# Finer pacing of the indirect gathers: tick counts, per-step gather budget and the tensor engine's pace increments

A Trainium2 kernel in raw Bass, reviewed for correctness before it was run.

## The reference

~~~python
import numpy as np
import jax
import jax.numpy as jnp
def _softmax(x, axis=-1):
    return jax.nn.softmax(x, axis=axis)
def _gelu(x):
    return jax.nn.gelu(x, approximate=True)
def _silu(x):
    return jax.nn.silu(x)
def _sigmoid(x):
    return jax.nn.sigmoid(x)
def _layernorm(x, axis=-1, eps=1e-05):
    m = jnp.mean(x, axis=axis, keepdims=True)
    v = jnp.var(x, axis=axis, keepdims=True)
    return (x - m) / jnp.sqrt(v + eps)
def _scatter_add(tgt, idx, src, axis=0):
    return tgt.at[idx].add(src)
def _segment_sum(src, seg, n):
    return jax.ops.segment_sum(src, seg, n)
kernel_name = 'mk_dlrm_tower_d1_rec_r8_00488c'
def setup_inputs(seed: int=0):
    np.random.seed(seed)
    _w = jnp.asarray
    def _rec_inputs():
        import jax
        import jax.numpy as jnp
        _tk = jax.random.key(seed)
        ids = jnp.stack([jax.random.randint(jax.random.fold_in(_tk, 200 + f), (2048,), 0, v, jnp.int32) for f, v in enumerate([12500, 1000, 12500, 1000, 125000, 1000, 1000, 1000, 1000, 1000, 12500, 1000, 12500, 1000, 12500, 1250, 1250, 12500, 1250, 1000, 12500, 1000, 12500, 1250, 12500, 1000])], axis=1)
        tbl_0 = 0.05 * jax.random.normal(jax.random.fold_in(_tk, 500 + 0), (12500, 128), jnp.float32)
        tbl_1 = 0.05 * jax.random.normal(jax.random.fold_in(_tk, 500 + 1), (1000, 128), jnp.float32)
        tbl_2 = 0.05 * jax.random.normal(jax.random.fold_in(_tk, 500 + 2), (12500, 128), jnp.float32)
        tbl_3 = 0.05 * jax.random.normal(jax.random.fold_in(_tk, 500 + 3), (1000, 128), jnp.float32)
        tbl_4 = 0.05 * jax.random.normal(jax.random.fold_in(_tk, 500 + 4), (125000, 128), jnp.float32)
        tbl_5 = 0.05 * jax.random.normal(jax.random.fold_in(_tk, 500 + 5), (1000, 128), jnp.float32)
        tbl_6 = 0.05 * jax.random.normal(jax.random.fold_in(_tk, 500 + 6), (1000, 128), jnp.float32)
        tbl_7 = 0.05 * jax.random.normal(jax.random.fold_in(_tk, 500 + 7), (1000, 128), jnp.float32)
        tbl_8 = 0.05 * jax.random.normal(jax.random.fold_in(_tk, 500 + 8), (1000, 128), jnp.float32)
        tbl_9 = 0.05 * jax.random.normal(jax.random.fold_in(_tk, 500 + 9), (1000, 128), jnp.float32)
        tbl_10 = 0.05 * jax.random.normal(jax.random.fold_in(_tk, 500 + 10), (12500, 128), jnp.float32)
        tbl_11 = 0.05 * jax.random.normal(jax.random.fold_in(_tk, 500 + 11), (1000, 128), jnp.float32)
        tbl_12 = 0.05 * jax.random.normal(jax.random.fold_in(_tk, 500 + 12), (12500, 128), jnp.float32)
        tbl_13 = 0.05 * jax.random.normal(jax.random.fold_in(_tk, 500 + 13), (1000, 128), jnp.float32)
        tbl_14 = 0.05 * jax.random.normal(jax.random.fold_in(_tk, 500 + 14), (12500, 128), jnp.float32)
        tbl_15 = 0.05 * jax.random.normal(jax.random.fold_in(_tk, 500 + 15), (1250, 128), jnp.float32)
        tbl_16 = 0.05 * jax.random.normal(jax.random.fold_in(_tk, 500 + 16), (1250, 128), jnp.float32)
        tbl_17 = 0.05 * jax.random.normal(jax.random.fold_in(_tk, 500 + 17), (12500, 128), jnp.float32)
        tbl_18 = 0.05 * jax.random.normal(jax.random.fold_in(_tk, 500 + 18), (1250, 128), jnp.float32)
        tbl_19 = 0.05 * jax.random.normal(jax.random.fold_in(_tk, 500 + 19), (1000, 128), jnp.float32)
        tbl_20 = 0.05 * jax.random.normal(jax.random.fold_in(_tk, 500 + 20), (12500, 128), jnp.float32)
        tbl_21 = 0.05 * jax.random.normal(jax.random.fold_in(_tk, 500 + 21), (1000, 128), jnp.float32)
        tbl_22 = 0.05 * jax.random.normal(jax.random.fold_in(_tk, 500 + 22), (12500, 128), jnp.float32)
        tbl_23 = 0.05 * jax.random.normal(jax.random.fold_in(_tk, 500 + 23), (1250, 128), jnp.float32)
        tbl_24 = 0.05 * jax.random.normal(jax.random.fold_in(_tk, 500 + 24), (12500, 128), jnp.float32)
        tbl_25 = 0.05 * jax.random.normal(jax.random.fold_in(_tk, 500 + 25), (1000, 128), jnp.float32)
        _rk = jax.random.fold_in(_tk, 7)
        r_dense_features = -0.000520686 + 1.00062 * jax.random.normal(jax.random.fold_in(_rk, 101), (2048, 128), jnp.float32)
        W_top1 = 0.0405887 * jax.random.normal(jax.random.fold_in(_tk, 801), (607, 512), jnp.float32)
        W_top2 = 0.0441942 * jax.random.normal(jax.random.fold_in(_tk, 802), (512, 256), jnp.float32)
        W_top3 = 0.0625 * jax.random.normal(jax.random.fold_in(_tk, 803), (256, 1), jnp.float32)
        b_top1 = jnp.zeros((512,), jnp.float32)
        b_top2 = jnp.zeros((256,), jnp.float32)
        return (r_dense_features, ids, tbl_0, tbl_1, tbl_2, tbl_3, tbl_4, tbl_5, tbl_6, tbl_7, tbl_8, tbl_9, tbl_10, tbl_11, tbl_12, tbl_13, tbl_14, tbl_15, tbl_16, tbl_17, tbl_18, tbl_19, tbl_20, tbl_21, tbl_22, tbl_23, tbl_24, tbl_25, W_top1, b_top1, W_top2, b_top2, W_top3)
    r_dense_features, ids, tbl_0, tbl_1, tbl_2, tbl_3, tbl_4, tbl_5, tbl_6, tbl_7, tbl_8, tbl_9, tbl_10, tbl_11, tbl_12, tbl_13, tbl_14, tbl_15, tbl_16, tbl_17, tbl_18, tbl_19, tbl_20, tbl_21, tbl_22, tbl_23, tbl_24, tbl_25, W_top1, b_top1, W_top2, b_top2, W_top3 = _rec_inputs()
    def _L0_rec_setup():
        import jax, jax.numpy as jnp
        import numpy as np
        NUM_SPARSE = 26
        EMBED_DIM = 128
        BATCH = 2048
        key = jax.random.key(seed)
        k1, k2 = jax.random.split(key)
        dense_features = jax.random.normal(k1, (BATCH, EMBED_DIM), dtype=jnp.float32)
        sparse_features = jax.random.normal(k2, (BATCH, NUM_SPARSE, EMBED_DIM), dtype=jnp.float32)
        return {'dense_features': dense_features, 'sparse_features': sparse_features}
    _L0_rec_all = _L0_rec_setup()
    _L0_rec_in = {k: v for k, v in _L0_rec_all.items() if k in ()}
    del _L0_rec_all
    return {'r_dense_features': r_dense_features, 'ids': ids, 'tbl_0': tbl_0, 'tbl_1': tbl_1, 'tbl_2': tbl_2, 'tbl_3': tbl_3, 'tbl_4': tbl_4, 'tbl_5': tbl_5, 'tbl_6': tbl_6, 'tbl_7': tbl_7, 'tbl_8': tbl_8, 'tbl_9': tbl_9, 'tbl_10': tbl_10, 'tbl_11': tbl_11, 'tbl_12': tbl_12, 'tbl_13': tbl_13, 'tbl_14': tbl_14, 'tbl_15': tbl_15, 'tbl_16': tbl_16, 'tbl_17': tbl_17, 'tbl_18': tbl_18, 'tbl_19': tbl_19, 'tbl_20': tbl_20, 'tbl_21': tbl_21, 'tbl_22': tbl_22, 'tbl_23': tbl_23, 'tbl_24': tbl_24, 'tbl_25': tbl_25, 'W_top1': W_top1, 'b_top1': b_top1, 'W_top2': W_top2, 'b_top2': b_top2, 'W_top3': W_top3}
def reference(r_dense_features, ids, tbl_0, tbl_1, tbl_2, tbl_3, tbl_4, tbl_5, tbl_6, tbl_7, tbl_8, tbl_9, tbl_10, tbl_11, tbl_12, tbl_13, tbl_14, tbl_15, tbl_16, tbl_17, tbl_18, tbl_19, tbl_20, tbl_21, tbl_22, tbl_23, tbl_24, tbl_25, W_top1, b_top1, W_top2, b_top2, W_top3):
    import jax
    import jax.numpy as jnp
    def _L0_rec_ref(dense_features, sparse_features):
        import jax, jax.numpy as jnp
        import numpy as np
        NUM_SPARSE = 26
        EMBED_DIM = 128
        BATCH = 2048
        F = NUM_SPARSE + 1
        combined = jnp.concatenate([dense_features[:, None, :], sparse_features], axis=1)
        interactions = jnp.einsum('bfd,bgd->bfg', combined, combined)
        iu, ju = jnp.triu_indices(F, k=1)
        interactions_flat = interactions[:, iu, ju]
        return jnp.concatenate([dense_features, interactions_flat], axis=1)
    e = jnp.stack([tbl_0[ids[:, 0]], tbl_1[ids[:, 1]], tbl_2[ids[:, 2]], tbl_3[ids[:, 3]], tbl_4[ids[:, 4]], tbl_5[ids[:, 5]], tbl_6[ids[:, 6]], tbl_7[ids[:, 7]], tbl_8[ids[:, 8]], tbl_9[ids[:, 9]], tbl_10[ids[:, 10]], tbl_11[ids[:, 11]], tbl_12[ids[:, 12]], tbl_13[ids[:, 13]], tbl_14[ids[:, 14]], tbl_15[ids[:, 15]], tbl_16[ids[:, 16]], tbl_17[ids[:, 17]], tbl_18[ids[:, 18]], tbl_19[ids[:, 19]], tbl_20[ids[:, 20]], tbl_21[ids[:, 21]], tbl_22[ids[:, 22]], tbl_23[ids[:, 23]], tbl_24[ids[:, 24]], tbl_25[ids[:, 25]]], axis=1)
    z = _L0_rec_ref(r_dense_features, e)
    z = z.reshape(z.shape[0], -1)
    h = jnp.concatenate([z, r_dense_features], axis=1)
    h = jnp.maximum(h @ W_top1 + b_top1, 0.0)
    h = jnp.maximum(h @ W_top2 + b_top2, 0.0)
    y = h @ W_top3
    return y
_drawn_inputs = setup_inputs
def setup_inputs(seed=0):
    import zlib
    import numpy as np
    out = dict(_drawn_inputs(seed))
    spreads = {'b_top1': (0.0, 0.1), 'b_top2': (0.0, 0.1)}
    factors = {}
    for name, (base, spread) in spreads.items():
        noise = np.random.default_rng([zlib.crc32(name.encode()), seed]).standard_normal(out[name].shape)
        drawn = base * np.exp(spread * noise) if base else spread * noise
        out[name] = jnp.asarray(drawn.astype(out[name].dtype))
    for name, factor in factors.items():
        out[name] = (out[name] * factor).astype(out[name].dtype)
    return out
~~~

## The kernel before

This version passed the check below.

Parts that the change does not touch are left out, as marked.

~~~python
from contextlib import ExitStack
import concourse.bass as bass
from concourse import mybir
F32 = mybir.dt.float32
F32R = mybir.dt.float32r
I32 = mybir.dt.int32
ALU = mybir.AluOpType
ACT = mybir.ActivationFunctionType
P = 128
QUAD = 32
PER = P // QUAD
TILES = 2
BANK = 512
NUM_TABLES = 26
SELECTED = [1, 3, 5, 6, 7, 8, 9, 11, 13, 19]
GATHERED = [f for f in range(NUM_TABLES) if f not in SELECTED]
def dlrm_kernel(nc: bass.Bass, dense, gathered_ids, selected_ids, tables, W1_dense, W1_pairs, b1, W2, W3_b2, out):
    B, D = dense.shape
    NT = len(tables)
    F = NT + 1
    H1 = W1_dense.shape[1]
    PAIRS = F * (F - 1) // 2
    MACRO = TILES * P
    NM = B // MACRO
    KP = W1_pairs.shape[0]
    KC = PAIRS // KP
    N1, N2 = H1 // P, W3_b2.shape[1] // 2
    H2 = N2 * P
    GROUPS = MACRO // PER
    first_pair = [f * F - f * (f + 1) // 2 for f in range(F)]
    assert D == P and F <= QUAD and 2 * F >= 2 * QUAD - 10 and MACRO <= BANK and (N1, N2) == (4, 2)
    NS = len(SELECTED)
    NG = len(GATHERED)
    SROWS = tables[SELECTED[0]].shape[0]
    VC = 8
    VK = SROWS // VC
    assert all(tables[f].shape[0] == SROWS for f in SELECTED) and VK * VC == SROWS and VK <= P
    EVEN = VK // 16 * 16
    TABLE_PARTS = (slice(0, EVEN), slice(EVEN, VK))
    HALF = VC // 2
    HOTS = 2
    IDS = 5
    assert NS % IDS == 0 and NS % 2 == 0
    PARTS = ("hi", "lo")
    slots = list(range(1 + NG))
    groups = [slots[i:i + 4] for i in range(0, 1 + NG, 4)]
    NGR = len(groups)
    UNIT_BANKS = 2
    PER_BANK = 4
    UNIT = UNIT_BANKS * PER_BANK
    UNITS = P // PER // UNIT
    SW = PER * F
    EARLY = 2
    X_ORDER = ([("rows", 0, 2), ("table", 0), ("rows", 0, 3), ("table", 1), ("rows", 0, 4), ("table", 2),
                ("rows", 1, 0), ("table", 3), ("rows", 1, 1), ("table", 4), ("rows", 1, 2), ("table", 5),
                ("rows", 1, 3), ("rows", 1, 4)] + [("table", j) for j in range(6, NS)]
               + [("next rows", 0, g) for g in range(EARLY)])
    X_USES = len(X_ORDER)
    assert X_USES % 2 == 0 and X_USES == 2 * NGR + NS and NGR == 5
    def is_last(m):
        return isinstance(m, int) and m == NM - 1
    def x_use(m, *step):
        if step[0] == "rows" and step[1] == 0 and step[2] < EARLY:
            return step[2] - EARLY
        return [use for use in X_ORDER if use[0] != "table" or not is_last(m)].index(step)
    def x_before(m, k, i=None):
        first = NS + EARLY + k
        return m * X_USES + first if i is None else m * (X_USES // 2) + (first + 1 - i) // 2
    def x_bank_of(k):
        return (NS + EARLY + k) % 2
    def start_use(j):
        return j - EARLY - NS
    def x_end(m, t):
        return x_use(m, "rows", t, NGR - 1) + 1
    assert F % 2 == 1 and 2 * GROUPS == P
    pair_banks = [list(range(f, min(f + 8, F - 1), 2)) for f in range(0, F - 1, 8)]
    Q_CHUNK = len(pair_banks)
    Q_H1 = Q_CHUNK + KC
    Q_H2 = Q_H1 + N1
    Q_Y = Q_H2 + N2
    T_USES = Q_Y + 1
    LAST_BANKS = [2, 3, 2, 3, 0, 2, 3, 1, 0, 2, 3, 1, 0, 2]
    assert T_USES % 2 == 0 and T_USES == len(LAST_BANKS)
    def tail_at(m, q):
        if is_last(m):
            i = LAST_BANKS[q]
            return i, LAST_BANKS[:q].count(i) + (m * (T_USES // 2) if i < 2 else 0)
        return q % 2, m * (T_USES // 2) + q // 2
    GATHERS = TILES * NG
    TICKS = 2 * NS + 2 * TILES * UNITS + (KC - 1) + N1 + N2
    SHIFTS = [8, 8, 8, 7, 6, 5, 4, 3]
    WHOLE = 20
    assert len(SHIFTS) == NM
    def ticks_of(m):
        if m < 0:
            return 0
        return TICKS - (m == 0) * (KC - 1 + N1 + N2) - (m == NM - 1) * (2 * NS)
    def pace_of(m, number):
        whole = WHOLE * GATHERS
        place = number * WHOLE + SHIFTS[m] * GATHERS
        now = m - 1 + place // whole
        return sum(ticks_of(k) for k in range(now)) + place % whole * ticks_of(now) // whole
    with ExitStack() as ctx:
        def sb(name, shape, dt=F32):
            return ctx.enter_context(nc.sbuf_tensor(name, shape, dt))
        def ps(name, shape):
            return ctx.enter_context(nc.psum_tensor(name, shape, F32))
        def sem(name):
            return ctx.enter_context(nc.semaphore(name))
        with nc.sbuf_tensor("stage", [P, 2 * N1 * MACRO + 2 * KC * MACRO], F32) as stage:
            pass
        h1 = sb("h1", [P, 2, N1, MACRO], F32R)
        pairs_t = sb("pairs_t", [P, 2, KC, MACRO], F32R)
        ident = sb("ident", [P, P])
        ids_sb = sb("ids_sb", [P, B // P, NG], I32)
        rows = [sb(f"rows{t}", [P, 1 + NG, D]) for t in range(TILES)]
        x = sb("x", [D, MACRO, F])
        dense_t = [sb(f"dense_t_{part}", [D, PER, GROUPS], F32R) for part in PARTS]
        gram = sb("gram", [SW, F - 1, GROUPS])
        pairs_y = sb("pairs", [P, PER, PAIRS])
        pairs = pairs_y[0:GROUPS]
        y = pairs_y[GROUPS:GROUPS + 1, 0, 0:MACRO]
        assert MACRO <= PAIRS
        w1d = [sb(f"w1d_{part}", [P, H1], F32R) for part in PARTS]
        w1p = [sb(f"w1p_{part}", [KP + 1, KC, H1], F32R) for part in PARTS]
        w2 = [sb(f"w2_{part}", [P, N1, H2], F32R) for part in PARTS]
        w3_bias2 = sb("w3_bias2", [P, 2 * N2])
        h2 = sb("h2", [P, N2, MACRO])
        table_hi = [sb(f"table_hi{j}", [VK, VC, D], F32R) for j in range(NS)]
        table_lo = [sb(f"table_lo{j}", [VK, VC, D], F32R) for j in range(NS)]
        picked = sb("picked", [D, NS, MACRO])
        row_i = sb("row_i", [P, VC], I32)
        row_f = sb("row_f", [P, VC])
        ids_all = sb("ids_all", [P, IDS, MACRO], I32)
        hot = [sb(f"hot{i}", [VK, HALF, MACRO], F32R) for i in range(HOTS)]
        RAW = VC * D
        x1_flat = x[:, P:, :].rearrange("d b f -> d (b f)")
        h1_stage = stage[:, 0:2 * N1 * MACRO]
        raw_homes = ([x1_flat[0:VK, i * RAW:(i + 1) * RAW] for i in range(3)]
                     + [stage[0:VK, i * RAW:(i + 1) * RAW] for i in range(3)]
                     + [picked[0:VK].rearrange("d j b -> d (j b)")[:, NS * MACRO - RAW:]])
        RAWS = len(raw_homes)
        table_raw = [home.rearrange("k (c d) -> k c d", c=VC) for home in raw_homes]
        raw_at = [0, 1, 2, 3, 4, 5, 6, 0, 1, 2]
        raw_use = [raw_at[:j].count(raw_at[j]) for j in range(NS)]
        assert len(raw_at) == NS and 3 * RAW <= P * F and RAW == 2 * H1 == N1 * H2
        w1a_raw = h1_stage[:, 0:H1]
        w1b_raw = h1_stage[:, H1:2 * H1]
        w2_raw = h1_stage[:, RAW:2 * RAW].rearrange("p (c n) -> p c n", c=N1)
        w1p_raw = stage[:, 2 * N1 * MACRO:].rearrange("p (c n) -> p c n", c=KC)
        assert 2 * MACRO == H1
        x_ps = [ps(f"x_ps{i}", [P, 4, P]) for i in range(2)]
        gram_ps = [ps(f"gram_ps{i}", [P, UNIT_BANKS, BANK]) for i in range(2)]
        tail_ps = [ps(f"tail_ps{i}", [P, BANK]) for i in range(2)]
        tail_banks = tail_ps + [b[:].rearrange("p a b -> p (a b)") for b in x_ps]
        ids_loaded = [sem("ids_loaded_first"), sem("ids_loaded_rest")]
        dense_loaded = [sem(f"dense_loaded{t}") for t in range(TILES)]
        weights_loaded = sem("weights_loaded")
        raw_loaded = [sem(f"raw_loaded{i}") for i in range(RAWS)]
        loads_begun = sem("loads_begun")
        hi_ready = sem("hi_ready")
        lo_ready = sem("lo_ready")
        ids_all_loaded = [sem(f"ids_all_loaded{i}") for i in range(IDS)]
        iota_ready = sem("iota_ready")
        rows_ready = sem("rows_ready")
        ident_ready = sem("ident_ready")
        ones_ready = sem("ones_ready")
        w_summed = sem("w_summed")
        w_hi_ready = [sem("w_hi_ready_act"), sem("w_hi_ready_dve")]
        w_lo_ready = sem("w_lo_ready")
        gathered = [[sem(f"gathered{t}_{g}") for g in range(NGR)] for t in range(TILES)]
        hot_ready = sem("hot_ready")
        hot_read = sem("hot_read")
        x_filled = sem("x_filled")
        x_moved = [sem(f"x_moved{i}") for i in range(2)]
        joined = [sem(f"joined{t}") for t in range(TILES)]
        dense_hi_kept = sem("dense_hi_kept")
        dense_kept = sem("dense_kept")
        pairs_hi_moved = sem("pairs_hi_moved")
        h1_hi_moved = sem("h1_hi_moved")
        h1_split = sem("h1_split")
        gram_filled = sem("gram_filled")
# ... lines 183 to 186 left out
        last_tail_filled = sem("last_tail_filled")
        paced = sem("paced")
        tail_moved = [sem(f"tail_moved{i}") for i in range(4)]
        stored = sem("stored")
        def x_slots(t, s0, s1):
            return x[:, t * P:(t + 1) * P, s0:s1]
        def tail_done(m, q):
            return (last_tail_filled, q + 1) if is_last(m) else (tail_filled, m * T_USES + (q + 1))
        def wait_tail_moved(eng, m, q):
            i, n = tail_at(m, q)
# ... lines 197 to 202 left out
        def _(sp):
            def load_dense(m, t):
                sp.dma_start(rows[t][:, 0, :], dense[bass.ds((m * TILES + t) * P, P), :]).then_inc(dense_loaded[t], 16)
            def load_ids_all(m, j):
                src = selected_ids[j:j + 1, bass.ds(m * MACRO, MACRO)]
                sp.dma_start(ids_all[:, j % IDS:j % IDS + 1, :],
                             src.partition_broadcast(P)).then_inc(ids_all_loaded[j % IDS], 16)
            def load_weights():
# ... lines 211 to 213 left out
                sp.dma_start(w1b_raw, W1_dense[D:, :]).then_inc(weights_loaded, 16)
                sp.dma_start(w1p_raw[0:KP], W1_pairs.rearrange("k (c n) -> k c n", c=KC)).then_inc(weights_loaded, 16)
                sp.dma_start(w1p_raw[KP:KP + 1, 0, :], b1.rearrange("(a n) -> a n", a=1)).then_inc(weights_loaded, 16)
                sp.dma_start(w2_raw, W2.rearrange("p (c n) -> p c n", c=N1)).then_inc(weights_loaded, 16)
                sp.dma_start(w3_bias2[:], W3_b2).then_inc(weights_loaded, 16)
            def load_ids(t0, t1, loaded):
                sp.dma_start(ids_sb[:, t0:t1, :].rearrange("p t f -> p (t f)"),
                             gathered_ids[:, t0 * NG:t1 * NG]).then_inc(loaded, 16)
            def load_table(j):
                if raw_use[j] > 0:
                    sp.wait_ge(hi_ready, raw_at.index(raw_at[j]) + 1)
                    sp.wait_ge(lo_ready, raw_at.index(raw_at[j]) + 1)
                src = tables[SELECTED[j]].rearrange("(k c) d -> k c d", c=VC)
                for part in TABLE_PARTS:
                    sp.dma_start(table_raw[raw_at[j]][part], src[part]).then_inc(raw_loaded[raw_at[j]], 16)
            load_ids(0, TILES, ids_loaded[0])
            for j in range(RAWS):
                if j < IDS:
                    load_ids_all(0, j)
                load_table(j)
            sp.sem_inc(loads_begun, 1)
            for t in range(TILES):
                load_dense(0, t)
            load_ids(TILES, B // P, ids_loaded[1])
            for j in range(IDS, NS):
                if IDS < j <= IDS + NS - RAWS:
                    load_table(RAWS + j - IDS - 1)
                sp.wait_ge(hot_ready, 2 * (j - IDS + 1))
                load_ids_all(0, j)
            load_weights()
            def next_inputs(m):
                for j in range(IDS):
                    sp.wait_ge(hot_ready, (m - 1) * (2 * NS) + 2 * (j + IDS + 1))
                    load_ids_all(m, j)
                for t in range(TILES):
                    if t == 0:
                        sp.wait_ge(x_filled, x_before(m - 1, x_use(m - 1, "rows", 0, 0) + 1))
                    else:
                        sp.wait_ge(x_filled, x_before(m - 1, x_use(m - 1, "rows", 1, 0) + 1))
                    load_dense(m, t)
                if m >= 3:
                    store(m - 3)
                for j in range(IDS, NS):
                    sp.wait_ge(hot_ready, m * (2 * NS) + 2 * (j - IDS + 1))
                    load_ids_all(m, j)
            def store(m):
                wait_tail_moved(sp, m, Q_Y)
                sp.dma_start(out[bass.ds(m * MACRO, MACRO), :].rearrange("b o -> o b"), y).then_inc(stored, 16)
            for m in range(1, NM):
                next_inputs(m)
            for m in range(NM - 3, NM):
                store(m)
            sp.wait_ge(stored, 16 * NM)
        @block.gpsimd
        def _(pool):
            def gather_group(m, t, g):
                if m > 0:
                    pool.wait_ge(x_filled, x_before(m - 1, x_use(m - 1, "rows", t, g) + 1))
                for slot in groups[g]:
                    if slot > 0:
                        number = t * NG + slot - 1
                        pace = pace_of(m, number)
                        if pace > 0:
                            pool.wait_ge(paced, pace)
                        pool.indirect_dma_start(
                            out=rows[t][:, slot, :], out_offset=None, in_=tables[GATHERED[slot - 1]],
                            in_offset=bass.IndirectOffsetOnAxis(ap=ids_sb[:, m * TILES + t, slot - 1:slot], axis=0)
                        ).then_inc(gathered[t][g], 16)
            pool.iota(row_i[:], pattern=[[1, VC]], base=0, channel_multiplier=VC).then_inc(iota_ready, 1)
            pool.memset(ident[:], 0.0).then_inc(ident_ready, 1)
            pool.wait_ge(ident_ready, 1)
            pool.affine_select(out=ident[:], in_=ident[:], compare_op=ALU.not_equal, fill=1.0, base=0,
                               pattern=[[-1, P]], channel_multiplier=1).then_inc(ident_ready, 1)
            pool.wait_ge(ids_loaded[0], 16)
            pool.wait_ge(loads_begun, 1)
            for m in range(NM):
                if m == 1:
                    pool.wait_ge(ids_loaded[1], 16)
                for t in range(TILES):
                    for g in range(NGR):
                        gather_group(m, t, g)
        @block.tensor
        def _(pe):
            def x_bank(m, k):
                i = x_bank_of(k)
                wait(pe, x_moved[i], x_before(m, k, i))
                return x_ps[i]
            def transposes(m, t, g):
                pe.wait_ge(gathered[t][g], (m + 1) * 16 * sum(slot > 0 for slot in groups[g]))
                if g == 0:
                    pe.wait_ge(dense_loaded[t], (m + 1) * 16)
                bank = x_bank(m, x_use(m, "rows", t, g))
                for j, slot in enumerate(groups[g]):
                    last = pe.transpose(bank[:, j, :], rows[t][:, slot, :], ident[:])
                last.then_inc(x_filled, 1)
            def select(m, j):
                if isinstance(m, int) and m < 0:
                    pe.wait_ge(hi_ready, j + 1)
                    pe.wait_ge(lo_ready, j + 1)
                    bank = x_bank(0, start_use(j))
                else:
                    bank = x_bank(m, x_use(m, "table", j))
                bank = bank[:].rearrange("p a b -> p (a b)")[:, 0:MACRO]
                for c in range(VC):
                    if c % HALF == 0:
                        pe.wait_ge(hot_ready, (m + 1) * (2 * NS) + (2 * j + c // HALF + 1))
                    v = hot[c // HALF][:, c % HALF, :]
                    first = pe.matmul(bank, table_hi[j][:, c, :], v, start=(c == 0), stop=False)
                    last = pe.matmul(bank, table_lo[j][:, c, :], v, start=False, stop=(c == VC - 1))
                    if c % HALF == HALF // 2 and not (isinstance(m, int) and m < 0):
                        first.then_inc(paced, 1)
                    if c == HALF - 1:
                        last.then_inc(hot_read, 1)
                last.then_inc(x_filled, 1)
            def gram_products(m, t, u):
                if u == 0:
                    for i in range(2):
                        pe.wait_ge(x_moved[i], x_before(m, x_end(m, t), i))
                    pe.wait_ge(joined[t], 2 * (m + 1))
                k = t * UNITS + u
                wait(pe, gram_moved[k % 2], m * UNITS + k // 2)
                for i in range(UNIT):
                    a = t * P + PER * (u * UNIT + i)
                    v = x[:, a:a + PER, :].rearrange("d s f -> d (s f)")
                    last = pe.matmul(
                        gram_ps[k % 2][0:SW, i // PER_BANK, (i % PER_BANK) * SW:(i % PER_BANK + 1) * SW],
                        v, v, start=True, stop=True)
                    if i % PER_BANK == PER_BANK // 2:
                        last.then_inc(paced, 1)
                last.then_inc(gram_filled, 1)
            def tail_bank(m, q):
                i, n = tail_at(m, q)
                wait(pe, tail_moved[i], n)
                return tail_banks[i]
            def tail_ready(m, q):
                for earlier in range(max(0, q - (4 if is_last(m) else 2)), q):
                    wait_tail_moved(pe, m, earlier)
            def pair_transposes(m, q):
                if q == 0:
                    for e in range(2):
                        pe.wait_ge(gram_moved[e], (m + 1) * UNITS)
                bank = tail_bank(m, q)
                for j, f in enumerate(pair_banks[q]):
                    last = pe.transpose(bank[:, j * SW:(j + 1) * SW],
                                        gram[:, f:f + 2, :].rearrange("p f g -> p (f g)"), ident[0:SW, 0:SW])
                last.then_inc(tail_done(m, 0)[0], 1)
            def chunk_transposes(m, c):
                tail_ready(m, sum(first_pair[fs[0]] < (c + 1) * KP for fs in pair_banks))
                bank = tail_bank(m, Q_CHUNK + c)
                pe.sem_inc(tail_begun, 1)
                for s in range(PER):
                    last = pe.transpose(bank[0:KP, s * GROUPS:(s + 1) * GROUPS],
                                        pairs[:, s, c * KP:(c + 1) * KP], ident[0:GROUPS, 0:GROUPS])
                    if c > 0 and s == 0:
                        last.then_inc(paced, 1)
                last.then_inc(tail_done(m, 0)[0], 1)
            def add_product(bank, w, v, start=False, stop=False):
                pe.matmul(bank, w[0], v[0], start=start, stop=False)
                pe.matmul(bank, w[0], v[1], start=False, stop=False)
                return pe.matmul(bank, w[1], v[0], start=False, stop=stop)
            def layer1(m, n):
                bank = tail_bank(m, Q_H1 + n)[:, 0:MACRO]
                cols = slice(n * P, (n + 1) * P)
                pe.wait_ge(dense_kept, m + 1)
                add_product(bank, [w[:, cols] for w in w1d], [v[:].rearrange("p s g -> p (s g)") for v in dense_t],
                            start=True)
                for c in range(KC):
                    wait_tail_moved(pe, m, Q_CHUNK + c)
                    k = slice(0, KP + (c == 0))
                    last = add_product(bank, [w[k, c, cols] for w in w1p], [pairs_t[k, i, c, :] for i in range(2)],
                                       stop=(c == KC - 1))
                    if c == 0:
                        last.then_inc(paced, 1)
                last.then_inc(tail_done(m, 0)[0], 1)
            def layer2(m, n):
                bank = tail_bank(m, Q_H2 + n)[:, 0:MACRO]
                cols = slice(n * P, (n + 1) * P)
                for c in range(N1):
                    wait_tail_moved(pe, m, Q_H1 + c)
                    last = add_product(bank, [w[:, c, cols] for w in w2], [h1[:, i, c, :] for i in range(2)],
                                       start=(c == 0), stop=(c == N1 - 1))
                    if c == 1:
                        last.then_inc(paced, 1)
                last.then_inc(tail_done(m, 0)[0], 1)
            def layer3(m):
                tail_ready(m, Q_Y)
                bank = tail_bank(m, Q_Y)
                for c in range(N2):
                    last = pe.matmul(bank[0:1, 0:MACRO], w3_bias2[:, c:c + 1], h2[:, c, :],
                                     start=(c == 0), stop=(c == N2 - 1))
                last.then_inc(tail_done(m, 0)[0], 1)
            def macro_tile(m, before):
                transposes(m, 0, 2)
                select(m, 0)
                if before:
                    pair_transposes(m - 1, 0)
                    pair_transposes(m - 1, 1)
                transposes(m, 0, 3)
                select(m, 1)
                if before:
                    pair_transposes(m - 1, 2)
                    pair_transposes(m - 1, 3)
                transposes(m, 0, 4)
                select(m, 2)
                if before:
                    chunk_transposes(m - 1, 0)
                    chunk_transposes(m - 1, 1)
                gram_products(m, 0, 0)
                transposes(m, 1, 0)
                if before:
                    chunk_transposes(m - 1, 2)
                gram_products(m, 0, 1)
                if before:
                    layer1(m - 1, 0)
                select(m, 3)
                transposes(m, 1, 1)
                gram_products(m, 0, 2)
                if before:
                    layer1(m - 1, 1)
                select(m, 4)
                transposes(m, 1, 2)
                gram_products(m, 0, 3)
                if before:
                    layer1(m - 1, 2)
                select(m, 5)
                transposes(m, 1, 3)
                if before:
                    layer1(m - 1, 3)
                transposes(m, 1, 4)
                select(m, 6)
                gram_products(m, 1, 0)
                if before:
                    layer2(m - 1, 0)
                select(m, 7)
                gram_products(m, 1, 1)
                if before:
                    layer2(m - 1, 1)
                select(m, 8)
                gram_products(m, 1, 2)
                select(m, 9)
                transposes(m + 1, 0, 0)
                gram_products(m, 1, 3)
                transposes(m + 1, 0, 1)
                if before:
                    layer3(m - 1)
            def last_tile(m):
                transposes(m, 0, 2)
                transposes(m, 0, 3)
                pair_transposes(m - 1, 0)
                pair_transposes(m - 1, 1)
                transposes(m, 0, 4)
                gram_products(m, 0, 0)
                gram_products(m, 0, 1)
                pair_transposes(m - 1, 2)
                pair_transposes(m - 1, 3)
                transposes(m, 1, 0)
                transposes(m, 1, 1)
                chunk_transposes(m - 1, 0)
                chunk_transposes(m - 1, 1)
                gram_products(m, 0, 2)
                gram_products(m, 0, 3)
                chunk_transposes(m - 1, 2)
# ... lines 476 to 492 left out
                layer3(m - 1)
                for c in range(KC):
                    chunk_transposes(m, c)
                for n in range(N1):
                    layer1(m, n)
                for n in range(N2):
                    layer2(m, n)
                layer3(m)
# ... lines 501 to 507 left out
            pe.wait_ge(ones_ready, 4)
            for m in range(1, NM - 1):
                macro_tile(m, True)
            last_tile(NM - 1)
        def gram_diagonal(eng, copy, e, m, k, unit):
            for s in reversed(range(PER)):
                if s < PER - 1:
                    eng.wait_ge(places_moved[e], (PER - 1) * (m * UNITS + unit) + PER - 1 - s)
                rows_s = slice(s * F // 64 * 64, (s + 1) * F)
                src = gram_ps[k % 2][rows_s, :, 0:PER_BANK * SW]
                src = src.rearrange("p b (i s f) -> p f s b i", s=PER, f=F)[:, 0:F - 1, s, :, :]
                dst = gram[rows_s, :, k * UNIT:(k + 1) * UNIT]
                last = copy(dst.rearrange("p f (b i) -> p f b i", b=UNIT_BANKS), src)
                last.then_inc(places_moved[e] if s > 0 else gram_moved[k % 2], 1)
        def pair_columns(copy, m, q):
            for j, f0 in enumerate(pair_banks[q]):
                for i in range(2):
                    f = f0 + i
                    block_f = tail_banks[tail_at(m, q)[0]][i * GROUPS:(i + 1) * GROUPS, j * SW:(j + 1) * SW]
                    n = F - 1 - f
                    last = copy(pairs[:, :, first_pair[f]:first_pair[f] + n],
                                block_f.rearrange("p (s f) -> p s f", f=F)[:, :, f + 1:F])
            return last
        @block.scalar
        def _(act):
            def copy(dst, src):
                return act.activation(dst, src, ACT.Copy)
            def transposes(m, t, g):
                k = x_use(m, "rows", t, g)
                bank = x_bank_of(k)
                act.wait_ge(x_filled, x_before(m, k + 1))
                if t == 0 and g == 0:
                    wait(act, dense_kept, m)
                n = len(groups[g])
                copy(x_slots(t, groups[g][0], groups[g][0] + n),
                     x_ps[bank][:, 0:n, :].rearrange("p f b -> p b f")).then_inc(x_moved[bank], 1)
            def pick(m, j):
                if isinstance(m, int) and m < 0:
                    if j == NS - RAW // MACRO:
                        act.wait_ge(lo_ready, RAWS)
# ... lines 548 to 556 left out
            def join(m, t, part):
                j0, j1 = part * IDS, (part + 1) * IDS
                wait(act, gram_filled, (m - 1) * (TILES * UNITS) + (t + 1) * UNITS)
                if t == 0:
                    k = start_use(j1 - 1) if m == 0 else x_use(m - 1, "table", j1 - 1)
# ... lines 562 to 570 left out
            def gram_products(m, t, u):
                k = t * UNITS + u
                if k % 2 == 0:
                    act.wait_ge(gram_filled, m * (TILES * UNITS) + (k + 1))
                    gram_diagonal(act, copy, 0, m, k, k // 2)
                elif isinstance(m, int) and m == 0 and t == 0:
                    act.wait_ge(gram_filled, k + 1)
                    gram_diagonal(act, copy, 2, 0, k, k // 2)
# ... lines 579 to 590 left out
            def layer2(m, n):
# ... lines 592 to 594 left out
                act.activation(h2[:, n, :], tail_banks[bank][:, 0:MACRO], ACT.Relu,
                               bias=w3_bias2[:, N2 + n:N2 + n + 1]).then_inc(tail_moved[bank], 1)
            def layer3(m):
                act.wait_ge(*tail_done(m, Q_Y))
# ... lines 599 to 671 left out
            def last_tile(m):
# ... lines 673 to 701 left out
                layer3(m - 1)
                for c in range(KC):
                    chunk_transposes(m, c)
                for n in range(N1):
                    layer1(m, n)
                for n in range(N2):
                    layer2(m, n)
                layer3(m)
# ... lines 710 to 720 left out
            macro_tile(0, False)
            for m in range(1, NM - 1):
                macro_tile(m, True)
            last_tile(NM - 1)
        @block.vector
        def _(dve):
            def copy(dst, src):
                return dve.tensor_copy(dst, src)
            def low_part(lo, whole, hi):
                return dve.tensor_tensor(lo, whole, hi.bitcast(F32), ALU.subtract)
            def build_hot(m, j):
                dve.wait_ge(ids_all_loaded[j % IDS], m * (16 * (NS // IDS)) + 16 * (j // IDS + 1))
                for h in range(2):
                    if h == 0:
                        wait(dve, hot_read, m * NS + j)
                    elif j > 0 and isinstance(m, int) and m == 0:
                        dve.wait_ge(x_filled, x_before(0, start_use(j - 1) + 1))
                    elif j > 0:
                        dve.wait_ge(x_filled, x_before(m - 1, x_use(m - 1, "table", j - 1) + 1))
                    elif isinstance(m, int) and m == 1:
                        dve.wait_ge(x_filled, x_before(0, start_use(NS - 1) + 1))
                    elif not (isinstance(m, int) and m == 0):
                        dve.wait_ge(x_filled, x_before(m - 2, x_use(m - 2, "table", NS - 1) + 1))
                    for c in range(HALF):
                        row = row_f[0:VK, h * HALF + c:h * HALF + c + 1]
                        last = dve.tensor_scalar(hot[h][:, c, :], ids_all[0:VK, j % IDS, :], row, None, ALU.is_equal)
                    last.then_inc(hot_ready, 1)
            def keep_dense(m):
                dve.wait_ge(dense_hi_kept, m + 1)
                src = x[:, :, 0].rearrange("d (g s) -> d s g", s=PER)
                low_part(dense_t[1][:], src, dense_t[0][:]).then_inc(dense_kept, 1)
            def gram_products(m, k):
                dve.wait_ge(gram_filled, m * (TILES * UNITS) + (k + 1))
                gram_diagonal(dve, copy, 1, m, k, k // 2 - UNITS // 2)
            def pair_transposes(m, q):
                dve.wait_ge(*tail_done(m, q))
                pair_columns(copy, m, q).then_inc(tail_moved[tail_at(m, q)[0]], 1)
            def chunk_transposes(m, c):
                q = Q_CHUNK + c
                dve.wait_ge(pairs_hi_moved, m * KC + (c + 1))
                bank = tail_at(m, q)[0]
                low_part(pairs_t[0:KP, 1, c, :], tail_banks[bank][0:KP, 0:MACRO],
                         pairs_t[0:KP, 0, c, :]).then_inc(tail_moved[bank], 1)
            def layer1(m, n):
                dve.wait_ge(h1_hi_moved, m * N1 + (n + 1))
                bank = tail_at(m, Q_H1 + n)[0]
                dve.scalar_tensor_tensor(h1[:, 1, n, :], tail_banks[bank][:, 0:MACRO], 0.0,
                                         h1[:, 0, n, :].bitcast(F32), ALU.max, ALU.subtract).then_inc(tail_moved[bank], 1)
            def macro_tile(m, before):
                build_hot(m + 1, 0)
                if before:
                    gram_products(m - 1, TILES * UNITS - 1)
                build_hot(m + 1, 1)
                if before:
# ... lines 775 to 806 left out
                build_hot(m + 1, 8)
                gram_products(m, UNITS + 1)
                build_hot(m + 1, 9)
            def split_w1d_high():
# ... lines 811 to 828 left out
            def last_tile(m):
                gram_products(m - 1, TILES * UNITS - 1)
                pair_transposes(m - 1, 1)
                pair_transposes(m - 1, 3)
# ... lines 833 to 845 left out
                pair_transposes(m, 3)
                for c in range(KC):
                    chunk_transposes(m, c)
                for n in range(N1):
                    layer1(m, n)
            for i in range(2):
# ... lines 852 to 863 left out
            macro_tile(0, False)
            for m in range(1, NM - 1):
                macro_tile(m, True)
            last_tile(NM - 1)
_INS = (["r_dense_features", "ids"] + [f"tbl_{f}" for f in range(NUM_TABLES)]
        + ["W_top1", "b_top1", "W_top2", "b_top2", "W_top3"])
def kernel(**inputs):
# ... lines 871 to 878 left out
    given["gathered_ids"] = _np.ascontiguousarray(
        ids.reshape(-1, P, len(GATHERED)).transpose(1, 0, 2).reshape(P, -1))
    of = [0] + [f + 1 for f in GATHERED + SELECTED]
    order = [(min(of[a], of[b]), max(of[a], of[b])) for a in range(len(of)) for b in range(a + 1, len(of))]
    place = {pair: i for i, pair in enumerate((f, g) for f in range(len(of)) for g in range(f + 1, len(of)))}
    d = inputs["r_dense_features"].shape[1]
    w = given.pop("W_top1")
    chunks = next(k for k in range(1, 9) if len(order) % k == 0 and len(order) // k <= P)
    pairs = w[d:d + len(order)][[place[pair] for pair in order]].reshape(chunks, -1, w.shape[1])
    given["W1_dense"] = _np.ascontiguousarray(_np.concatenate([w[:d], w[d + len(order):]]))
    given["W1_pairs"] = _np.ascontiguousarray(pairs.transpose(1, 0, 2).reshape(pairs.shape[1], -1))
    w2 = given.pop("W_top2")
# ... lines 891 to 894 left out
    for name, a in given.items():
        arrays[f"in_{name}_dram"] = a
        aps[name] = nc.dram_tensor(f"in_{name}_dram", a.shape, _mybir.dt.from_np(a.dtype), kind="ExternalInput").ap()
    batch = inputs["r_dense_features"].shape[0]
    out = nc.dram_tensor("out_0_dram", (batch, 1), _mybir.dt.float32, kind="ExternalOutput").ap()
# ... lines 900 to 902 left out
    r = _run(nc, [arrays], core_ids=[0])
    return r.results[0]["out_0_dram"]
~~~

## The change

The change spreads the 256 indirect gathers more evenly over the tensor engine's work, so that descriptor generation neither bursts nor starves the transposes. The tensor engine increments `paced` at more places: row transposes, pair transposes, all chunk transposes, and each accumulation step but the last of layers 1 and 2. `BEGUN` states how many gathers should start during each step, counting the opening selects as step 0. `pace_of` interpolates within a step to give the tick that each gather waits for.

~~~diff
--- before.py
+++ after.py
@@ -86,21 +86,26 @@
             i = LAST_BANKS[q]
             return i, LAST_BANKS[:q].count(i) + (m * (T_USES // 2) if i < 2 else 0)
         return q % 2, m * (T_USES // 2) + q // 2
     GATHERS = TILES * NG
-    TICKS = 2 * NS + 2 * TILES * UNITS + (KC - 1) + N1 + N2
-    SHIFTS = [8, 8, 8, 7, 6, 5, 4, 3]
-    WHOLE = 20
-    assert len(SHIFTS) == NM
-    def ticks_of(m):
-        if m < 0:
-            return 0
-        return TICKS - (m == 0) * (KC - 1 + N1 + N2) - (m == NM - 1) * (2 * NS)
+    SELECT_TICKS = NS * VC // 2
+    ROW_TICKS = sum(len(g) > 1 for g in groups)
+    PRODUCT_TICKS = 2 * TILES * UNITS
+    LAYER_TICKS = sum(len(fs) > 1 for fs in pair_banks) + KC + N1 * KC + N2 * (N1 - 1)
+    BEGUN = [22, 22, 34, 34, 34, 34, 34, 34]
+    assert len(BEGUN) == NM and sum(BEGUN) + 8 == NM * GATHERS
+    def ticks_of(step):
+        if step == 0:
+            return SELECT_TICKS
+        return SELECT_TICKS + TILES * ROW_TICKS + PRODUCT_TICKS + (step > 1) * LAYER_TICKS
     def pace_of(m, number):
-        whole = WHOLE * GATHERS
-        place = number * WHOLE + SHIFTS[m] * GATHERS
-        now = m - 1 + place // whole
-        return sum(ticks_of(k) for k in range(now)) + place % whole * ticks_of(now) // whole
+        number += m * GATHERS
+        ticks = 0
+        for step, begun in enumerate(BEGUN + [GATHERS]):
+            if number < begun:
+                return ticks + number * ticks_of(step) // begun
+            number -= begun
+            ticks += ticks_of(step) + (step == 0) * EARLY
     with ExitStack() as ctx:
         def sb(name, shape, dt=F32):
             return ctx.enter_context(nc.sbuf_tensor(name, shape, dt))
         def ps(name, shape):
@@ -304,8 +309,10 @@
                     pe.wait_ge(dense_loaded[t], (m + 1) * 16)
                 bank = x_bank(m, x_use(m, "rows", t, g))
                 for j, slot in enumerate(groups[g]):
                     last = pe.transpose(bank[:, j, :], rows[t][:, slot, :], ident[:])
+                    if j == 0 and len(groups[g]) > 1:
+                        last.then_inc(paced, 1)
                 last.then_inc(x_filled, 1)
             def select(m, j):
                 if isinstance(m, int) and m < 0:
                     pe.wait_ge(hi_ready, j + 1)
@@ -355,17 +362,19 @@
                 bank = tail_bank(m, q)
                 for j, f in enumerate(pair_banks[q]):
                     last = pe.transpose(bank[:, j * SW:(j + 1) * SW],
                                         gram[:, f:f + 2, :].rearrange("p f g -> p (f g)"), ident[0:SW, 0:SW])
+                    if j == 0 and len(pair_banks[q]) > 1:
+                        last.then_inc(paced, 1)
                 last.then_inc(tail_done(m, 0)[0], 1)
             def chunk_transposes(m, c):
                 tail_ready(m, sum(first_pair[fs[0]] < (c + 1) * KP for fs in pair_banks))
                 bank = tail_bank(m, Q_CHUNK + c)
                 pe.sem_inc(tail_begun, 1)
                 for s in range(PER):
                     last = pe.transpose(bank[0:KP, s * GROUPS:(s + 1) * GROUPS],
                                         pairs[:, s, c * KP:(c + 1) * KP], ident[0:GROUPS, 0:GROUPS])
-                    if c > 0 and s == 0:
+                    if s == 0:
                         last.then_inc(paced, 1)
                 last.then_inc(tail_done(m, 0)[0], 1)
             def add_product(bank, w, v, start=False, stop=False):
                 pe.matmul(bank, w[0], v[0], start=start, stop=False)
@@ -375,15 +384,15 @@
                 bank = tail_bank(m, Q_H1 + n)[:, 0:MACRO]
                 cols = slice(n * P, (n + 1) * P)
                 pe.wait_ge(dense_kept, m + 1)
                 add_product(bank, [w[:, cols] for w in w1d], [v[:].rearrange("p s g -> p (s g)") for v in dense_t],
-                            start=True)
+                            start=True).then_inc(paced, 1)
                 for c in range(KC):
                     wait_tail_moved(pe, m, Q_CHUNK + c)
                     k = slice(0, KP + (c == 0))
                     last = add_product(bank, [w[k, c, cols] for w in w1p], [pairs_t[k, i, c, :] for i in range(2)],
                                        stop=(c == KC - 1))
-                    if c == 0:
+                    if c < KC - 1:
                         last.then_inc(paced, 1)
                 last.then_inc(tail_done(m, 0)[0], 1)
             def layer2(m, n):
                 bank = tail_bank(m, Q_H2 + n)[:, 0:MACRO]
@@ -391,9 +400,9 @@
                 for c in range(N1):
                     wait_tail_moved(pe, m, Q_H1 + c)
                     last = add_product(bank, [w[:, c, cols] for w in w2], [h1[:, i, c, :] for i in range(2)],
                                        start=(c == 0), stop=(c == N1 - 1))
-                    if c == 1:
+                    if c < N1 - 1:
                         last.then_inc(paced, 1)
                 last.then_inc(tail_done(m, 0)[0], 1)
             def layer3(m):
                 tail_ready(m, Q_Y)
~~~

## The check

The check is the build for the chip, then a run in the instruction-level simulator with its race detector on. The run must end, and the outputs must be finite and agree with the reference within bounds. The ways it can end:

A. it passes
B. a data race: two accesses to the same memory (SBUF, PSUM or DRAM) that nothing orders, a PSUM bank conflict among them
C. a semaphore race: a wait that different increments can meet, or an increment or clear that is not ordered with a wait and can change what the wait sees
D. deadlock or hang: instructions wait on each other for ever, whether the build finds the cycle, the simulator stops, or the run times out
E. NaN or inf turns up in an output or on the way
F. wrong values: finite, but they differ from the reference by more than the check allows
G. a read of memory that was never written or still holds another tile's data, or an access out of bounds
H. the build refuses the kernel: no space, an operand or instruction that the hardware rules do not allow, or a check of the builder such as low-precision accumulation
I. the chip stops the program with an error

## The review, before the run

Constants: NM=8, NS=10, NG=16, GATHERS=32, VC=8, HALF=4, UNITS=4, KC=3, N1=4, N2=2, EARLY=2. `groups` has sizes 4,4,4,4,1. `pair_banks` has sizes 4,4,4,1.

The change touches no buffer, bank, shape or operand. It touches one semaphore, `paced`, which the tensor engine increments and the Pool queue waits on. The risk is a count that does not match.

**Ticks the new formula expects.**
- `SELECT_TICKS = NS * VC // 2` is 40, which is four per select.
- `ROW_TICKS` is 4 and `PRODUCT_TICKS` is 16.
- `LAYER_TICKS` is 3+3+12+6 = 24.
- Step 0 is therefore 40 plus EARLY = 42, step 1 is 64, and later steps are 88.

**Ticks the code emits.**
- Row transposes: one per group longer than one, so 8 per full macro tile. This matches.
- Gram products: i=2 and i=6 over 8 units give 16. This matches.
- Pair transposes 3, chunk transposes 3, layer 1 4×(1+2)=12, layer 2 2×3=6. All match.
- Select: the diff leaves it alone; the offset after the hunk before it is +7, and so is that of the hunk after it. It still reads `if c % HALF == HALF // 2 and not (isinstance(m, int) and m < 0)`. Only c=2 and c=6 tick, so each select gives two, and the opening selects with m=-1 give none.

A full set of selects therefore gives 20 rather than 40. Step 0 gives 0 from its selects rather than 40.

**The opening trip.** Pool runs `gather_group(0, 0, 0)`, slots 1, 2 and 3, as numbers 0, 1 and 2. With `BEGUN[0]` = 22 the paces are 0, 1·40//22 = 1 and 2·40//22 = 3. Number 0 goes out. Number 1 then stops at `pool.wait_ge(paced, pace)` with pace 1.

The tensor engine runs the ten opening selects first (`start_use(j)` runs from -12 to -3), and none of them ticks. It then reaches `transposes(0, 0, 0)`, whose first line waits for `gathered[0][0]` to reach 16·3 = 48. Only number 0 has been issued, so that semaphore stops at 16.

The new tick in `transposes` sits behind that wait. Every other tick (gram products, selects with m≥0, layers) comes later in the same in-order queue. Pool waits for a tick and the tensor engine waits for Pool's gathers, so neither can move. The startup lines are left out, but the `x_use` numbering fixes this order. The old `pace_of` gave 0 for the first 21 gathers, so the old version never depended on startup ticks.

**Later budget.** The start would not be the only trouble. The last gather, number 255, asks for 42+64+6·88+7·88//32 = 653. The program emits about 2+44+6·68+70 = 524 in all. The shortage lies in the select count and is not one of rounding.

**Checked and found safe.**
- `sum(BEGUN) + 8` = 256, and `pace_of` returns a value for every number up to 255, so the asserts hold and no `None` reaches a wait.
- No instruction carries both a pace increment and a completion increment. The length guards, `c < KC - 1` and `c < N1 - 1` keep the last instruction free, and chunk transposes tick at s=0 of four.
- `add_product` returns its last matmul, so `.then_inc(paced, 1)` on it is legal.
- All increments of `paced` come from one in-order engine, so the count is monotone and no wait is ambiguous.
- Reuse of `rows` is still guarded by Pool's `x_filled` wait for m>0, `x` by the scalar engine's `gram_filled` and `dense_kept` waits, and the PSUM banks by their moved semaphores. The change alters no data, accumulation flags or numerics.

The place that deserves the least trust is `SELECT_TICKS` with the `step == 0` branch, set against the increment condition in `select`.

Chances: A 3%, B 1%, C 1%, D 93%, E 0.5%, F 0.5%, G 0.5%, H 0.5%, I 0%.

Forecast: D.

## The result

The version deadlocked.

~~~text
DeadlockException: Deadlock detected!
simulate(): machine quiescent with 14 timeline(s) still parked — deadlock:
  core 0 I-117: parked on SemWait { wait: SyncWait { sync_type: semaphore, id: 140, ant_name: Some("x_filled"), wait_mode: sem_ge_imm, wait_value: Some(11), wait_reg: None }, receive_overhead_ns: 0 }
  core 0 I-1608: parked on SemWait { wait: SyncWait { sync_type: semaphore, id: 128, ant_name: Some("gathered0_0"), wait_mode: sem_ge_imm, wait_value: Some(48), wait_reg: None }, receive_overhead_ns: 12 }
  core 0 I-306: parked on SemWait { wait: SyncWait { sync_type: semaphore, id: 159, ant_name: Some("paced"), wait_mode: sem_ge_imm, wait_value: Some(1), wait_reg: None }, receive_overhead_ns: 8 }
  core 0 I-5247: parked on SemWait { wait: SyncWait { sync_type: semaphore, id: 140, ant_name: Some("x_filled"), wait_mode: sem_ge_imm, wait_value: Some(11), wait_reg: None }, receive_overhead_ns: 8 }
  core 0 I-5249: parked on DeviceAcquire { device: Engine { engine: Activation, component: WAIT_STAGE }, role: OTHER, parts: DeviceParts { mask: 65535, mode: 0 } }
  core 0 I-6417: parked on SemWait { wait: SyncWait { sync_type: semaphore, id: 139, ant_name: Some("hot_read"), wait_mode: sem_ge_imm, wait_value: Some(11), wait_reg: None }, receive_overhead_ns: 7 }
  core 0 I-6418: parked on DeviceAcquire { device: Engine { engine: DVE, component: WAIT_STAGE }, role: OTHER, parts: DeviceParts { mask: 65535, mode: 0 } }
  core 0 I-6419: parked on DeviceAcquire { device: Engine { engine: DVE, component: WAIT_STAGE }, role: OTHER, parts: DeviceParts { mask: 65535, mode: 0 } }
  core 0 I-6420: parked on DeviceAcquire { device: Engine { engine: DVE, component: WAIT_STAGE }, role: OTHER, parts: DeviceParts { mask: 65535, mode: 0 } }
  core 0 I-6422: parked on DeviceAcquire { device: Engine { engine: DVE, component: WAIT_STAGE }, role: OTHER, parts: DeviceParts { mask: 65535, mode: 0 } }
  core 0 I-6423: parked on DeviceAcquire { device: Engine { engine: DVE, component: WAIT_STAGE }, role: OTHER, parts: DeviceParts { mask: 65535, mode: 0 } }
  core 0 I-6424: parked on DeviceAcquire { device: Engine { engine: DVE, component: WAIT_STAGE }, role: OTHER, parts: DeviceParts { mask: 65535, mode: 0 } }
  core 0 I-6425: parked on DeviceAcquire { device: Engine { engine: DVE, component: WAIT_STAGE }, role: OTHER, parts: DeviceParts { mask: 65535, mode: 0 } }
  core 0 I-6427: parked on DeviceAcquire { device: Engine { engine: DVE, component: WAIT_STAGE }, role: OTHER, parts: DeviceParts { mask: 65535, mode: 0 } }
  Core 0: PL waits for PE, PE waits for PL.
[cut]
~~~

## The repair

A later version passed the same check. Against the failing version:

~~~diff
--- before.py
+++ after.py
@@ -321,19 +321,19 @@
                 else:
                     bank = x_bank(m, x_use(m, "table", j))
                 bank = bank[:].rearrange("p a b -> p (a b)")[:, 0:MACRO]
                 for c in range(VC):
                     if c % HALF == 0:
                         pe.wait_ge(hot_ready, (m + 1) * (2 * NS) + (2 * j + c // HALF + 1))
                     v = hot[c // HALF][:, c % HALF, :]
                     first = pe.matmul(bank, table_hi[j][:, c, :], v, start=(c == 0), stop=False)
                     last = pe.matmul(bank, table_lo[j][:, c, :], v, start=False, stop=(c == VC - 1))
-                    if c % HALF == HALF // 2 and not (isinstance(m, int) and m < 0):
+                    if c % 2 == 1:
                         first.then_inc(paced, 1)
                     if c == HALF - 1:
                         last.then_inc(hot_read, 1)
                 last.then_inc(x_filled, 1)
             def gram_products(m, t, u):
                 if u == 0:
                     for i in range(2):
                         pe.wait_ge(x_moved[i], x_before(m, x_end(m, t), i))
                     pe.wait_ge(joined[t], 2 * (m + 1))
~~~

## Why

The fault lies between the new count and an increment the change did not touch. `pace_of` now assumes that the opening selects tick: `SELECT_TICKS = NS * VC // 2` is 40, and `ticks_of(0)` returns it. `select` still carried `if c % HALF == HALF // 2 and not (isinstance(m, int) and m < 0):`. That line gives two ticks per select instead of four, and none when m is -1.

**Code order on the Pool queue.** With `BEGUN[0]` = 22, number 0 has pace 0 and is issued without a wait. Number 1 has pace 1*40//22 = 1, so `pool.wait_ge(paced, pace)` stands in front of the second gather. Number 2 would ask for 3.

**Code order on the tensor queue.** First come the ten selects with m = -1, which add nothing to `paced`. Next is `transposes(0, 0, 0)`. Its wait on `gathered[t][g]` for 16 * 3 = 48 stands ahead of its transposes, and the first tick sits on one of those transposes.

The tensor engine therefore waits for two gathers that Pool holds back, and Pool waits for a tick that comes after the tensor engine's wait. The tool prints exactly this pair: `gathered0_0` with `wait_value: Some(48)`, `paced` with `wait_value: Some(1)`, and `PL waits for PE, PE waits for PL.`

The other parked entries follow from it:
- `x_filled` at 11 is `x_before(0, x_use(0, "rows", 0, 0) + 1)`. The ten selects brought it to 10, and the eleventh increment belongs to the blocked transposes. By the code, SP (`next_inputs(1)`) and the scalar engine both ask for this value.
- `hot_read` at 11 is `build_hot(1, 1)`. Each opening select raised it once, to 10.
- The `DeviceAcquire` entries are instructions queued behind the parked scalar and vector waits.

These two values also place the stall after all ten opening selects.

**The repair.** It replaces the condition with `if c % 2 == 1:`. This does two things. It drops the m < 0 exception, so step 0 really emits 40 ticks before the first row transposes. It also ticks at c = 1, 3, 5 and 7, four per select, which is what `SELECT_TICKS` counts. Pool's pace of 1 and 3 is then met by the first select, and 48 is reachable.

The increment sits on `first`, the high-part matmul, while `hot_read` and `x_filled` sit on `last`, so no instruction gains a second increment. The repair is this one line, and it cures the cause: in steps 0 to 7 the emitted count now equals the counted one. The last tile runs no selects and emits fewer than the 88 that `ticks_of` gives its step, but the last gather asks for only 19 of them. No wait was removed.

Both halves appear necessary. Dropping only the exception would give 20 opening ticks. A hand count along `macro_tile(0, False)`, taking the two early row transposes as the only other startup ticks, reaches 37 before `transposes(0, 1, 1)`. That call needs gather 22, whose pace is 42. This variant was not run.

The new ticks in row transposes, pair transposes, chunks and layers stay as they were and did not cause the stall.

The evidence does not settle whether the new pacing is faster. The startup lines are left out, so the order there comes from `x_use` and the parked values.

## On a chip

Yes, it would hang on the chip as well: Pool's wait on `paced` and the tensor engine's wait on `gathered[0][0]` each need the other to move first, and no timing changes that. This rests on the order of waits and increments in the code, and on the Trainium skill page "Debugging Trainium Hangs", which lists an unsatisfiable set of semaphore waits among the causes of a kernel hang; no chip run is shown.

## The review in hindsight

The review was right about both the cause and the letter. The deciding step was to set each term of the new tick sum against the increments actually emitted, and to notice that `select` was outside the diff: "Only c=2 and c=6 tick, so each select gives two, and the opening selects with m=-1 give none." It then traced the first trip with numbers and got pace 1 for the second gather and 48 for the transposes. The tool printed those same two values.

It also compared with the old formula, which asked for 0 ticks for the first 21 gathers. That explains why the silent opening selects had been harmless before. The total it worked out, 653 asked against about 524 emitted, showed that lifting the startup exception alone would not be enough; the repair changed the rate too. The startup lines were left out, and the review said that it inferred their order from `x_use`. The run bears that inference out.

## What to carry to other kernels

When a change recomputes how many increments a semaphore should have had by some point, count the increments at every emitting site, above all the sites the diff leaves alone. Look for conditions that switch an increment off on the opening trip, and work out the first non-zero wait with real numbers. When one queue throttles another, check that the ticks needed for the first wait are emitted before the throttled engine's consumer itself blocks.
